# A change to a kernel

A Trainium2 kernel in raw Bass. Each change is traced through the code before it is run; then its result is given, and at the end why.

## The inputs

From the reference program:

~~~python
kernel_name = 'mk_flamingo_gated_d4_seqx_r8_63cf46'
~~~

The reference program's inputs, by name, type and shape:

~~~text
x: float32 [4, 256, 128]
ctx_1024: float32 [4, 1601, 128]
ctxb_2048x8: float32 [4, 1601, 8]
mask_1x1xSxS2_bk1: bool [1, 1, 256, 1601]
g_xattn: float32 [4]
g_ffn: float32 [4]
L0_xattn_Wq: float32 [128, 128]
L0_xattn_bq: float32 [128]
L0_xattn_Wk: float32 [128, 128]
L0_xattn_bk: float32 [128]
L0_xattn_Wv: float32 [128, 128]
L0_xattn_bv: float32 [128]
L0_xattn_Wo: float32 [128, 128]
L0_xattn_bo: float32 [128]
L0_ffn_W_fc: float32 [512, 128]
L0_ffn_ln_w: float32 [512]
L0_ffn_ln_b: float32 [512]
L0_ffn_W_proj: float32 [128, 512]
L1_xattn_q_w: float32 [128, 128]
L1_xattn_q_b: float32 [128]
L1_xattn_k_w: float32 [128, 128]
L1_xattn_k_b: float32 [128]
L1_xattn_v_w: float32 [128, 128]
L1_xattn_v_b: float32 [128]
L1_xattn_kg_w: float32 [128, 128]
L1_xattn_kg_b: float32 [128]
L1_xattn_vg_w: float32 [128, 128]
L1_xattn_vg_b: float32 [128]
L1_xattn_out_w: float32 [128, 128]
L1_xattn_out_b: float32 [128]
L1_xattn_gate: float32 []
L1_ffn_Wr: float32 [128, 8]
L1_ffn_W1: float32 [8, 128, 512]
L1_ffn_b1: float32 [8, 512]
L1_ffn_W2: float32 [8, 512, 128]
L1_ffn_b2: float32 [8, 128]
L2_xattn_wq: float32 [128, 128]
L2_xattn_wk: float32 [128, 128]
L2_xattn_wv: float32 [128, 128]
L2_xattn_wo: float32 [128, 128]
L2_ffn_w_freq_real: float32 [128, 128]
L2_ffn_w_freq_imag: float32 [128, 128]
L2_ffn_bias: float32 [128]
L3_xattn_Wq: float32 [128, 128]
L3_xattn_Wk: float32 [128, 128]
L3_xattn_Wv: float32 [128, 128]
L3_xattn_Wo: float32 [128, 128]
L3_ffn_gate_w: float32 [128, 8]
L3_ffn_gate_b: float32 [8]
L3_ffn_w1: float32 [8, 128, 256]
L3_ffn_b1: float32 [8, 256]
L3_ffn_w2: float32 [8, 256, 128]
L3_ffn_b2: float32 [8, 128]
~~~

## The kernel

This version passes the check below. Parts that the changes do not touch are left out, as marked.

~~~python
from contextlib import ExitStack
import concourse.bass as bass
from concourse import mybir
F32 = mybir.dt.float32
F16 = mybir.dt.float16
U8 = mybir.dt.uint8
ALU = mybir.AluOpType
ACT = mybir.ActivationFunctionType
AX = mybir.AxisListType
P = 128
B, S, D = 4, 256, 128
H, DH = 16, 8
S2 = 1601
TOK = B * S
LAYERS = 4
NT = TOK // P
QT = S // P
# ... lines 18 to 27 stand in the diff
MIN_MAX = -30000.0
TINY = 1e-30
PRODUCTS = ((1, 0), (0, 0), (0, 1))
WSCALE = 256.0
FULL = S2 // P
TAIL = S2 - FULL * P
KT = FULL + 1
LKT = S // P
# ... lines 36 to 45 stand in the diff
        banks[-1] = banks[-3]
    return banks
class Run:
    def __init__(self, index, layer, nk, mask, before):
# ... lines 50 to 72 stand in the diff
        return (k - (k > self.turn) if first else par + 1 + k) % 2
    def pieces(self, first=False):
        return [(k, None if k == self.turn else k - (k > self.turn)) for k in range(self.uses) if not (first and k == self.turn)]
def runs():
    out = []
    for layer, nk, mask in ((0, S2, False), (1, S, False), (1, S2, False), (2, S2, False), (3, S2, True)):
        out.append(Run(len(out), layer, nk, mask, out[-1] if out else None))
# ... lines 80 to 86 stand in the diff
SQUARE = [("L0_xattn_Wq", 0), ("L0_xattn_Wk", 0), ("L0_xattn_Wv", 0), ("L0_xattn_Wo", 0),
          ("L1_xattn_q_w", 1), ("L1_xattn_k_w", 1), ("L1_xattn_v_w", 1), ("L1_xattn_kg_w", 1),
# ... lines 89 to 91 left out
SQ = {n: i for i, (n, _) in enumerate(SQUARE)}
TURNED = [i for i, (_, t) in enumerate(SQUARE) if t]
# ... lines 94 to 116 left out
def flamingo(nc, a, out):
    ctx = ExitStack()
    with ctx:
        def sb(name, shape, dt=F32):
            return ctx.enter_context(nc.sbuf_tensor(name, shape, dt))
        def sem(name):
            return ctx.enter_context(nc.semaphore(name))
# ... lines 124 to 130 left out
        ident16 = sb("ident16", [P, P], F16)
        mask_eye = sb("mask_eye", [P, P], F16)
# ... lines 133 to 140 left out
        v_all = sb("v_all", [P, B, KT, VW])
        v_loc = sb("v_loc", [P, B, LKT, VW])
        gate = sb("gate", [P, B, KT])
        gate_e = sb("gate_e", [P, B, KT])
        qf = sb("qf", [P, TOK])
        q1c = sb("q1c", [P, TOK], F16)
# ... lines 147 to 163 stand in the diff
        on_loc = sb("on_loc", [P, NT, D])
        rec = sb("rec", [P, NT, H])
# ... lines 166 to 205 left out
        hT = [m[:, :, :, :].rearrange("p a b q -> p (a b q)").rearrange("p (c n) -> p c n", c=4) for m in early_mem]
        one16 = v_loc[:, :, :, :].rearrange("p b k d -> p (b k d)").bitcast(F16)[:, 0:S2]
        masked = [m.bitcast(F16)[:, 0:2 * (S2 // 4 + 1)].rearrange("p (z n) -> p z n", z=2)
# ... lines 209 to 214 stand in the diff
        gate_in = kp2[1][:, 0:2 * B * KT * 8].bitcast(F32).rearrange("p (b k c) -> p b k c", b=B, k=KT)
        above, tied = [k2c[:, i, 0:2 * NT * E1 * E1].bitcast(F32).rearrange("p (t e j) -> p t e j", t=NT, e=E1)
                       for i in range(2)]
        lk1, lk2 = [xn[:, 4 * i:4 * i + 4, :].rearrange("p t d -> p (t d)").bitcast(F16) for i in range(2)]
        free16 = v_all[:, :, :, :].rearrange("p b k d -> p (b k d)").bitcast(F16)
# ... lines 220 to 228 left out
        pa = [ctx.enter_context(nc.psum_tensor(f"score_ring_{i}", [P, 2, 512], F32)) for i in range(2)]
        pe_ = [ctx.enter_context(nc.psum_tensor(f"exp_ring_{i}", [P, 512], F32)) for i in range(3)]
        po = ctx.enter_context(nc.psum_tensor("pv_bank", [P, 512], F32))
        PB = [pa[0][:, 0, :], pa[0][:, 1, :], pa[1][:, 0, :], pa[1][:, 1, :],
              pe_[0][:, :], pe_[1][:, :], pe_[2][:, :], po[:, :]]
        ctxT_d = dram("ctxT_d", [B, P, S2], F32)
        k_d = [dram(f"k_d{r.index}", [UNITS, P, r.nk], F16) for r in RUNS]
        q_d = [dram(f"q_d{l}", [UNITS, P, S], F16) for l in range(4)]
        ld_x, ld_w, ld_wt, ld_cols, ld_rows, ld_mask, ld_gate, ld_misc, ld_fc = [
            sem(n) for n in ("ld_x", "ld_w", "ld_wt", "ld_cols", "ld_rows", "ld_mask", "ld_gate", "ld_misc", "ld_fc")]
        consts = sem("consts")
        dconst = sem("dconst")
        padded0, padded = sem("padded0"), sem("padded")
        w_turned, w_kept = sem("w_turned"), sem("w_kept")
        prep_v = sem("prep_v")
        prep_a = sem("prep_a")
# ... lines 245 to 259 stand in the diff
        o_t, o_rec, o_inv, o_n, o_add, on_t, on_e, y_ps, y_t, x_ok = [
            sem(n) for n in ("o_t", "o_rec", "o_inv", "o_n", "o_add", "on_t", "on_e", "y_ps", "y_t", "x_ok")]
        f_up, f_act, f_st0, f_st, f_n, f_t, f_ht, f_dn, f_x = [
            sem(n) for n in ("f_up", "f_act", "f_st0", "f_st", "f_n", "f_t", "f_ht", "f_dn", "f_x")]
        r_ps, r_v, r_a, r_ct, r_cc, r_b = [sem(n) for n in ("r_ps", "r_v", "r_a", "r_ct", "r_cc", "r_b")]
        e_up, e_act, e_dn, e_acc, e_b = [sem(n) for n in ("e_up", "e_act", "e_dn", "e_acc", "e_b")]
        x_1, x_2, e_w1, e_w2, e_h2 = [sem(n) for n in ("x_1", "x_2", "e_w1", "e_w2", "e_h2")]
        stored, passed, passed_sp, passed_p = [sem(n) for n in ("stored", "passed", "passed_sp", "passed_p")]
# ... lines 268 to 274 left out
        def _(sp):
# ... lines 276 to 286 left out
            for name, k in COLS:
                src = a[name]
                if len(src.shape) == 2:
                    src = src.rearrange("e (c p) -> (e c) p", p=P)
                else:
                    src = src.rearrange("(c p) -> c p", p=P)
                sp.dma_start(cols_raw[COL[name]:COL[name] + k, :], src).then_inc(ld_cols, 16)
            for name, k in ROWS:
                if name != "zero":
                    src = a[name]
                    src = src.rearrange("(a n) -> a n", a=1) if len(src.shape) == 1 else src
# ... lines 298 to 319 left out
            def k_prep(r):
# ... lines 321 to 331 left out
                for b in range(B):
# ... lines 333 to 337 left out
                    elif b + 2 < B:
                        c_load(r, g, b + 2)
                    k_store(r, g, b)
                    if b == 1:
                        sp.wait_ge(q_out, 16 * (12 + 8 * r.layer))
                        if r.layer:
# ... lines 344 to 352 stand in the diff
                        else:
                            sp.wait_ge(k_out[0], 48 * (B // 2 * g + 1))
                        loads_start(RUNS[LOCAL] if r.layer == 1 else r)
            def c_load(r, g, b):
                n = B * g + b
                sp.wait_ge(k_ps, 4 * (n - 1))
                sp.wait_ge(v_ps, 4 * (n - 1))
                sp.dma_start(ctxT[:, b % 2, :], ctxT_d[b]).then_inc(c_ld[b % 2], 16)
            def k_store(r, g, b):
                n = B * g + b
                sp.wait_ge(k_1, 4 * (n + 1))
                for part in (0, 2):
                    sp.dma_start(split_rows(k_d[r.index], b, part), k1c[:, b % 2, 0:S2]).then_inc(k_out[b % 2], 16)
                sp.wait_ge(k_2, 4 * (n + 1))
                sp.dma_start(split_rows(k_d[r.index], b, 1), k2c[:, b % 2, 0:S2]).then_inc(k_out[b % 2], 16)
            def q_store(l):
                sp.wait_ge(q_2, 2 * (l + 1))
                for b in range(B):
                    for part, src in ((0, q1c), (1, q1c), (2, q2c))[:2 if l else 3]:
# ... lines 372 to 380 stand in the diff
                pass1(r, 0, 0)
                pass1(r, 1, 1)
                if r.u0:
# ... lines 384 to 399 stand in the diff
                        pass2(r, n + 1, 1 - par)
                unit(0, 0, first=True)
                with sp.Fori(0, (UNITS - 4) // 2) as t:
                    unit(2 * t + 1, 1)
                    unit(2 * t + 2, 0)
                unit(UNITS - 3, 1)
# ... lines 406 to 435 left out
        def _(pool):
# ... lines 437 to 450 left out
            def weights(which):
                for i, (name, turned) in which:
                    dst = wraw[:, TURNED.index(i), :] if turned else wsq[:, i, :]
# ... lines 454 to 462 left out
            def local_store():
                pool.wait_ge(lk_2, 2)
                for b in range(B):
                    rows_ = k_d[LOCAL][4 * b:4 * b + 4].rearrange("g (i r) n -> (g i) r n", r=R)
# ... lines 467 to 482 left out
            def unit_v(r):
# ... lines 484 to 488 left out
                def copy(b, g, par):
                    src = v[:, b, :, R * g:R * g + R].rearrange("p k (j d) -> p k j d", d=DH)
                    if r.layer == 0:
                        pool.tensor_tensor(vg[par][:, :, :, 0:DH], src,
                                           gate[:, b, :].unsqueeze(2).unsqueeze(3).broadcast_to([P, KT, HG, DH]),
                                           ALU.mult).then_inc(vg_ok, 1)
                    else:
                        pool.tensor_copy(vg[par][:, 0:r.kt, :, 0:DH], src).then_inc(vg_ok, 1)
                for g in range(2):
                    if r.u0:
# ... lines 499 to 509 stand in the diff
                if l:
                    pool.wait_ge(q_2, 2 * (l + 1))
                    for b in range(B):
                        pool.dma_start(
                            q_d[l][4 * b:4 * b + 4].rearrange("g (i r) n -> (g i) r n", r=R)[:, 2 * DH:3 * DH, :],
                            q2c[:, b * S:b * S + S]).then_inc(q_out2, 16)
                if l == 1:
                    local_store()
                if l == 0:
                    weights([w for w in enumerate(SQUARE) if w[1][1]])
                    pool.wait_ge(dconst, 4)
                    for r in RUNS[1:]:
                        for b in range(B):
# ... lines 523 to 528 stand in the diff
                        unit_v(r)
                if l == 1:
                    pool.wait_ge(o_n, NT * 3)
                    pool.tensor_tensor(on[:, :, :], on[:, :, :], on_loc[:, :, :], ALU.add).then_inc(o_add, 1)
# ... lines 533 to 545 left out
        def _(act):
# ... lines 547 to 553 left out
            def spread_vectors():
# ... lines 555 to 559 left out
                act.activation(spread[:, 512:NROW], PB[2][:, 0:NROW - 512], ACT.Copy).then_inc(prep_a, 1)
# ... lines 561 to 563 left out
            def weights():
                for m in range(0, len(TURNED), 4):
                    k = min(4, len(TURNED) - m)
# ... lines 567 to 572 stand in the diff
                act.activation(wfcT[:, :], PB[7], ACT.Copy).then_inc(prep_a, 1)
                act.wait_ge(prep_p, 5)
                act.activation(wprT[:, :, :], PB[4].rearrange("p (c d) -> p c d", c=4), ACT.Copy).then_inc(prep_a, 1)
                act.wait_ge(prep_p, 6)
                act.activation(a12[:, :, :], PB[5][:, 0:2 * D].rearrange("p (k d) -> p k d", k=2), ACT.Copy
                               ).then_inc(prep_a, 1)
                act.wait_ge(prep_p, 7)
                act.activation(mfreq[:, :], PB[6][:, 0:D], ACT.Copy, scale=1.0 / D).then_inc(prep_a, 1)
# ... lines 581 to 592 left out
            def k_split(r):
                g = r.ctx
                w = S2 // 4
                for b in range(B):
# ... lines 597 to 604 left out
                    for c in range(4):
                        lo = c * w + min(c, 1)
# ... lines 607 to 609 left out
                    for c in range(0 if BV[r.index] else 4):
                        k = 4 if c < 3 else 1
                        pr = P if c < 3 else TAIL
# ... lines 613 to 623 left out
            def local_split():
                for m in range(2):
                    act.wait_ge(lk_ps, m + 1)
                    act.activation(lk1[:, m * 512:m * 512 + 512], PB[2 + m], ACT.Identity,
# ... lines 628 to 647 stand in the diff
                    unit(2 * t + 1, 1)
                    unit(2 * t + 2, 0)
                unit(UNITS - 1, 1)
                evac(UNITS - 1)
            def post(l):
                for m in range(2):
                    act.wait_ge(on_t, 2 * l + m + 1)
                    act.activation(onT[:, m * 512:m * 512 + 512], PB[4 + m], ACT.Copy).then_inc(on_e, 1)
# ... lines 656 to 712 left out
        def _(dve):
            dve.memset(cols_raw[:, :], 0.0).then_inc(dconst, 1)
            dve.memset(rows[0:1, :], 0.0).then_inc(dconst, 1)
# ... lines 716 to 725 stand in the diff
                dve.tensor_reduce(wabs[:, 1:2], wpr_raw[:, :], AX.X, ALU.add, apply_absolute_value=True).then_inc(prep_w, 1)
                dve.wait_ge(prep_p0, 1)
                half = 0.5 / (HID0 * D)
                dve.tensor_scalar(whalf[:, 0, :], PB[7][:, 0:2], half, 0.5e-6, ALU.mult, ALU.add).then_inc(prep_w, 1)
                dve.wait_ge(prep_w, 3)
                dve.tensor_scalar(whalf[:, 1, :], whalf[:, 0, :], -1.0, None, ALU.mult).then_inc(prep_w, 1)
# ... lines 732 to 739 left out
                dve.tensor_reduce(gate[:, :, :], gate_in[:, :, :, :], AX.X, ALU.add, apply_absolute_value=True
                                  ).then_inc(prep_v, 1)
                dve.wait_ge(prep_a, 6)
                dve.tensor_scalar(gate_e[:, :, :], gate_e[:, :, :], 1.0, None, ALU.add).then_inc(prep_v, 1)
                dve.wait_ge(prep_v, 2)
                dve.reciprocal(gate[:, :, :], gate_e[:, :, :]).then_inc(prep_v, 1)
                dve.tensor_scalar(lgate[:, 1:2], lgate[:, 0:1], 1.0, None, ALU.add).then_inc(prep_v, 1)
                dve.wait_ge(prep_v, 4)
# ... lines 748 to 761 stand in the diff
            dve.wait_ge(ld_x, 16)
# ... lines 763 to 776 left out
            def k_split(r):
                g = r.ctx
                w = S2 // 4
                for b in range(B):
# ... lines 781 to 785 left out
                    for c in range(4):
                        lo = c * w + min(c, 1)
# ... lines 788 to 792 left out
                    for c in range(4 if BV[r.index] else 0):
                        k = 4 if c < 3 else 1
                        pr = P if c < 3 else TAIL
# ... lines 796 to 811 left out
            def local_split():
                dve.wait_ge(padded, 16 * B * (len(RUNS) - 1))
                for m in range(2):
                    sl = slice(m * 512, m * 512 + 512)
                    dve.wait_ge(lk_1, m + 1)
                    dve.scalar_tensor_tensor(out=lk2[:, sl], in0=PB[2 + m], scalar=col(BK[LOCAL]),
                                             in1=lk1[:, sl], op0=ALU.add, op1=ALU.subtract).then_inc(lk_2, 1)
                for m in range(2):
                    dve.wait_ge(lk_ps, 3 + m)
                    dve.tensor_tensor(v_loc[:, 2 * m:2 * m + 2, :, :],
                                      PB[4 + m].rearrange("p (b k d) -> p b k d", b=2, k=2),
# ... lines 823 to 877 stand in the diff
                for m in range(0, NT, 4):
                    for T in range(m, m + 4):
                        dve.wait_ge(o_t, NT * r.index + T + 1)
                        dve.tensor_scalar(rec0[:, T, :], bank(T)[:, :, DH], TINY, None, ALU.max).then_inc(o_rec, 1)
# ... lines 882 to 979 left out
            def experts(which, hid):
# ... lines 981 to 996 left out
                def add(e, hf):
# ... lines 998 to 1059 left out
        def _(pe):
# ... lines 1061 to 1063 left out
            def ctx_turn(b):
                pe.wait_ge(ctx_in[b % 2], 32 * (b // 2 + 1))
                for m in range(4):
# ... lines 1067 to 1070 left out
                    for k in range(4 * m, min(4 * m + 4, KT)):
                        pr = P if k < FULL else TAIL
# ... lines 1073 to 1084 left out
            def weights():
                pe.wait_ge(k_2, 8)
                pe.wait_ge(v_ok, 8)
                pe.wait_ge(ld_wt, 16 * len(TURNED))
                for m in range(len(TURNED)):
# ... lines 1090 to 1095 stand in the diff
                for c in range(4):
                    ins = pe.transpose(PB[7][:, c * P:c * P + P], tern[:, 0, c * D:c * D + D], ident[:, :])
# ... lines 1098 to 1105 left out
                pe.matmul(PB[5][:, D:2 * D], wfreq[:, 1, :], C_, start=True, stop=False)
                pe.matmul(PB[5][:, D:2 * D], wfreq[:, 0, :], N_, start=False, stop=True).then_inc(prep_p, 1)
# ... lines 1108 to 1114 stand in the diff
                    ins = pe.transpose(PB[T // 4][:, (T % 4) * P:(T % 4) * P + P], xn[:, T, :], ident[:, :])
                    if T % 4 == 3:
                        ins.then_inc(ln_t, 1)
            def kv(r):
                g = r.ctx
                w = S2 // 4
                pe.wait_ge(q_f, 2 * (r.layer + 1))
                for b in range(B):
# ... lines 1123 to 1131 left out
                    for c in range(4):
                        if b:
                            pe.wait_ge(k_2, 4 * (n - 1) + c + 1)
                        lo = c * w + min(c, 1)
                        pe.matmul(PB[c][:, 0:w + (c == 0)], sq(WK[r.index]), ctxT[:, b % 2, lo:lo + w + (c == 0)],
                                  start=True, stop=True).then_inc(k_ps, 1)
                    for c in range(4):
                        if b:
                            pe.wait_ge(v_ok, 4 * (n - 1) + c + 1)
                        for k in range(4 * c, min(4 * c + 4, KT)):
                            pr = P if k < FULL else TAIL
# ... lines 1143 to 1152 left out
            def local_kv():
# ... lines 1154 to 1160 left out
                                        sq(WV[LOCAL]), start=True, stop=True)
                    ins.then_inc(lk_ps, 1)
# ... lines 1163 to 1217 stand in the diff
                    if ahead == "unit":
                        todo += [None] * r.pause + [(2, k) for k in range(r.ahead)]
                    elif ahead:
                        todo += [None]
# ... lines 1222 to 1245 stand in the diff
                for k in range(r.ahead):
                    piece(1, 1, k)
                unit(0, 0, prev=False)
                with pe.Fori(0, UNITS // 2 - 2) as t:
                    unit(2 * t + 1, 1)
                    unit(2 * t + 2, 0)
# ... lines 1252 to 1258 stand in the diff
                pe.wait_ge(o_ok, FREE_PV + r.u0 + (tiles[-1] // QT + 1) * HG)
                for T in tiles:
                    b, qt = T // QT, T % QT
# ... lines 1262 to 1416 left out
~~~

## The check

Each version is built for the chip and then run in the instruction-level simulator with its race detector on. The run must end, and the outputs must be finite and agree with the reference within bounds. A version can fail by a data race, a semaphore race, a deadlock, NaN or inf, wrong values, a read of memory that it has not written, or a refusal by the build. The simulator fills memory that was never written with NaN and refuses most reads of bytes that still belong to an earlier tile.

## Change 1, to the kernel above

~~~diff
--- before.py
+++ after.py
@@ -18,10 +18,9 @@
 HG = 4
 UNITS = B * H // HG
 PAUSE = 2
-PAIRS = HG // 2
 R = 32
 KQ = 3 * DH
-KM = KQ + 2
+KM = KQ + 1
 SCALE = 1.0 / DH ** 0.5
 LN_EPS = 1e-5
 BIG = 60000.0
@@ -36,10 +35,10 @@
 VW = D
 E1, HID0, HID1, HID3 = 8, 512, 512, 256
 def chunk_cols(nk):
+    w = S2 // 4
     if nk == S2:
-        w = S2 // 4
-        return [(0, w + 1, 2), (2 * w + 1, w, 2)]
-    return [(0, nk, 1)]
+        return [(0, w + 1), (w + 1, w), (2 * w + 1, w), (3 * w + 1, w)]
+    return [(0, nk)]
 def ring(n, size):
     banks = [f % size for f in range(n)]
     if banks[-1] == banks[0]:
@@ -50,23 +49,35 @@
         self.index, self.layer, self.nk, self.mask = index, layer, nk, mask
         self.ctx = {0: 0, 2: 1, 3: 2, 4: 3}.get(index)
         self.local = nk == S
-        self.turn, self.ahead = (2, 9) if self.local else (3, 7)
+        self.turn, self.ahead = (2, 5) if self.local else (3, 7)
         self.pause = 0 if self.local else PAUSE
         self.tail, self.gap = (3, 2) if self.local else (16, 6)
         self.chunks = chunk_cols(nk)
         self.kt = (nk + P - 1) // P
-        self.fills = PAIRS * self.kt
-        self.c = QT * HG * len(self.chunks)
+        self.np = (self.kt + 1) // 2
+        self.fills = HG * self.np
+        self.c = QT * HG * len(self.chunks) // 2
         self.uses = self.c + 1
         self.banks = ring(2 * self.fills, 3)
         self.u0 = before.u0 + UNITS if before else 0
         self.use0 = before.use0 + UNITS * before.uses if before else 0
         self.fill0 = before.fill0 + UNITS * before.fills if before else 0
-        self.step0 = before.step0 + UNITS * before.kt if before else 0
+        self.step0 = before.step0 + UNITS * before.np if before else 0
     def keys(self, s):
         return min(P, self.nk - s * P)
+    def tiles(self, sp):
+        return range(2 * sp, min(2 * sp + 2, self.kt))
+    def banks_of(self, j):
+        n = len(self.chunks)
+        if self.mask:
+            qt, m, i = j // (2 * HG), j // HG % 2, j % HG
+            return qt, [(i, 2 * m), (i, 2 * m + 1)]
+        qt, c, m = j // (2 * n), j // 2 % n, (j + 1) % 2
+        return qt, [(2 * m, c), (2 * m + 1, c)]
     def back(self, f):
         return next(d for d in range(1, 9) if self.banks[f - d] == self.banks[f])
+    def turn_use(self, n):
+        return self.use0 + UNITS * self.uses - 1 if isinstance(n, int) and n == UNITS - 1 else self.use(n + 1, self.turn)
     def use(self, n, k, first=False):
         return self.use0 + (k - (k > self.turn) if first else n * self.uses - 1 + k)
     def slot(self, par, k, first=False):
@@ -80,7 +91,7 @@
     return out
 RUNS = runs()
 LOCAL = 1
-IN_DMAS = 16 * (1 + HG) // 2
+IN_DMAS = 16 * 2 // 2
 FREE_SCORE, FREE_EXP, FREE_PT, FREE_PV = 2, 5, 2, 1
 FREE_UP, FREE_HID, FREE_ACC, FREE_W = 4, 3, 8, 4
 ROUTE_V = [(3, 12, 0), (15, 24, 12)]
@@ -147,17 +158,17 @@
         q2c = sb("q2c", [P, TOK], F16)
         kp1 = [sb(f"kp1_{i}", [P, S2 + 1], F16) for i in range(2)]
         kp2 = [sb(f"kp2_{i}", [P, S2 + 1], F16) for i in range(2)]
-        qp1 = [sb(f"qp1_{i}", [P, HG, S], F16) for i in range(2)]
-        qp2 = [sb(f"qp2_{i}", [P, HG, S], F16) for i in range(2)]
+        qp1 = [sb(f"qp1_{i}", [P, S], F16) for i in range(2)]
+        qp2 = [sb(f"qp2_{i}", [P, S], F16) for i in range(2)]
+        zero16 = sb("zero16", [P, S], F16)
         vg = [sb(f"vg_{i}", [P, KT, HG, R]) for i in range(2)]
         early_mem = [sb(f"early_{i}", [P, 2, HG, S]) for i in range(2)]
-        pt = [m[:, 0, :, :] for m in early_mem]
-        mx = [sb(f"mx_{i}", [P, QT * HG, 2]) for i in range(2)]
+        pt = [m[:, :, :, :].rearrange("p a b q -> p (a b q)").rearrange("p (h s q) -> p h s q", h=HG, s=2)
+              for m in early_mem]
+        mx = [sb(f"mx_{i}", [P, 4, QT * HG]) for i in range(2)]
         nm = [sb(f"nm_{i}", [P, QT, HG]) for i in range(2)]
-        nmc = [sb(f"nmc_{i}", [P, QT, HG]) for i in range(2)]
-        m16 = [sb(f"m16_{i}", [P, QT, 2, HG], F16) for i in range(2)]
-        ms = [sb(f"ms_{i}", [2 * HG, S], F16) for i in range(2)]
-        mask01 = sb("mask01", [P, QT, S2], F16)
+        m16 = [sb(f"m16_{i}", [P, QT, P], F16) for i in range(2)]
+        maskT = sb("maskT", [P, KT + 1, S], F16)
         mask_add = sb("mask_add", [P, QT, 4, S2 // 4 + 1], F16)
         o_all = sb("o_all", [P, UNITS, S])
         on = sb("on", [P, NT, D])
@@ -209,6 +220,7 @@
                   for m in (wfcT[:, :], wprT[:, :, :].rearrange("p c d -> p (c d)"))]
         ctx_raw = o_all[:, :, :].rearrange("p u q -> p (u q)")[:, 0:2 * KT * D].rearrange(
             "p (b k d) -> p b k d", b=2, d=D)
+        mask01 = [m[:, :, :].rearrange("p t d -> p (t d)").bitcast(F16)[:, 0:S2] for m in (on, on_loc)]
         mask8 = kp1[1][:, 0:S2].bitcast(U8).rearrange("p (t n) -> p t n", t=QT)
         wfc_raw = kp1[0][:, 0:2 * HID0].bitcast(F32).rearrange("p (c d) -> p c d", d=D)
         wpr_raw = kp2[0][:, 0:2 * HID0].bitcast(F32)
@@ -245,15 +257,15 @@
         prep_p = sem("prep_p")
         ctx_t, ctx_e = sem("ctx_t"), sem("ctx_e")
         prep_w, prep_p0, f_ve, f_rs, r_acc = [sem(n) for n in ("prep_w", "prep_p0", "f_ve", "f_rs", "r_acc")]
-        ctx_in, ctx_out, c_ld, k_out, in1, in2, m_in, e_w = [
-            [sem(f"{n}_{i}") for i in range(2)] for n in ("ctx_in", "ctx_out", "c_ld", "k_out", "in1", "in2", "m_in", "e_w")]
+        ctx_in, ctx_out, c_ld, k_out, in1, in2, e_w = [
+            [sem(f"{n}_{i}") for i in range(2)] for n in ("ctx_in", "ctx_out", "c_ld", "k_out", "in1", "in2", "e_w")]
+        mask_t, mask_e, prep_m, q_zero = sem("mask_t"), sem("mask_e"), sem("prep_m"), sem("q_zero")
         ln_st, ln_mv, ln_ve, ln_rs, ln_xn, ln_t, ln_xt = [
             sem(n) for n in ("ln_st", "ln_mv", "ln_ve", "ln_rs", "ln_xn", "ln_t", "ln_xt")]
         q_ps, q_f, q_1, q_2, q_out, q_out2 = [sem(n) for n in ("q_ps", "q_f", "q_1", "q_2", "q_out", "q_out2")]
         k_ps, v_ps, k_1, k_2, v_ok = [sem(n) for n in ("k_ps", "v_ps", "k_1", "k_2", "v_ok")]
         lk_ps, lk_1, lk_2, lk_out, lv_ok = [sem(n) for n in ("lk_ps", "lk_1", "lk_2", "lk_out", "lv_ok")]
         score, score_free = sem("score"), sem("score_free")
-        q_kept = sem("q_kept")
         mx_done, m_ok = sem("mx_done"), sem("m_ok")
         fill, exped = sem("fill"), sem("exped")
         pv, o_ok, vg_ok = sem("pv"), sem("o_ok"), sem("vg_ok")
@@ -344,9 +356,9 @@
                             sp.wait_ge(q_out2, 16 * 4 * r.layer)
                         if r.layer == 0:
                             sp.wait_ge(padded0, 16 * B)
-                            sp.wait_ge(dconst, 7)
+                            sp.wait_ge(q_zero, 16 * B * LAYERS)
                             sp.wait_ge(prep_w, 10)
-                            sp.wait_ge(prep_v, 11)
+                            sp.wait_ge(prep_v, 10)
                         if r.layer == 1:
                             sp.wait_ge(padded, 16 * B * (len(RUNS) - 1))
                             sp.wait_ge(lk_out, 16 * 12)
@@ -372,9 +384,7 @@
                         sp.dma_start(split_rows(q_d[l], b, part), src[:, b * S:b * S + S]).then_inc(q_out, 16)
             def pass1(r, n, par):
                 sp.dma_start(kp1[par][:, 0:r.nk], k_d[r.index][n]).then_inc(in1[par], 16)
-                for i in range(HG):
-                    sp.dma_start(qp1[par][R * i:R * i + KQ, i, :], q_d[r.layer][n, R * i:R * i + KQ, :]
-                                 ).then_inc(in1[par], 16)
+                sp.dma_start(qp1[par][:, :], q_d[r.layer][n]).then_inc(in1[par], 16)
             def pass2(r, n, par):
                 sp.dma_start(kp2[par][:, 0:r.nk], k_d[r.index][n]).then_inc(in2[par], 16)
             def loads_start(r):
@@ -384,16 +394,11 @@
                     sp.wait_ge(fill, r.fill0)
                 pass2(r, 0, 0)
             def loads(r):
-                def maxima(n, par):
-                    sp.dma_start(qp2[par][KQ:KQ + 2, :, :], ms[par][:, :]).then_inc(m_in[par], 16)
                 def unit(n, par, p1=True, p2=True, first=False):
-                    sp.wait_ge(q_kept, r.u0 + n + 1)
+                    sp.wait_ge(score_free, FREE_SCORE + r.turn_use(n) + 1)
                     sp.sem_inc(passed_sp, 1)
                     if p1:
                         pass1(r, n + 2, par)
-                    sp.wait_ge(score_free, FREE_SCORE + (r.use(n + 1, r.turn) if p2 else
-                                                         r.use0 + UNITS * r.uses - 1) + 1)
-                    maxima(n, par)
                     if p2:
                         if not first:
                             sp.wait_ge(fill, r.fill0 + n * r.fills)
@@ -499,11 +504,11 @@
                         pool.wait_ge(pv, FREE_PT + r.step0)
                     copy(0, g, g)
                 for g in range(2, 4):
-                    pool.wait_ge(pv, FREE_PT + r.step0 + (g - 1) * r.kt)
+                    pool.wait_ge(pv, FREE_PT + r.step0 + (g - 1) * r.np)
                     copy(0, g, g % 2)
                 with pool.Fori(1, B) as b:
                     for g in range(4):
-                        pool.wait_ge(pv, FREE_PT + r.step0 + (4 * b + g - 1) * r.kt)
+                        pool.wait_ge(pv, FREE_PT + r.step0 + (4 * b + g - 1) * r.np)
                         copy(b, g, g % 2)
             for l in range(LAYERS):
                 norm(ln_at(l, 0))
@@ -523,6 +528,11 @@
                             pool.dma_start(
                                 k_d[r.index][4 * b:4 * b + 4].rearrange("g (i r) n -> (g i) r n", r=R)[:, KQ:R, :],
                                 one16[:, 0:r.nk]).then_inc(padded, 16)
+                    pool.wait_ge(dconst, 6)
+                    for q in q_d:
+                        for b in range(B):
+                            pool.dma_start(q[4 * b:4 * b + 4].rearrange("g (i r) n -> (g i) r n", r=R)[:, KQ:R, :],
+                                           zero16[:, :]).then_inc(q_zero, 16)
                     pool.wait_ge(prep_v, 3)
                 for r in RUNS:
                     if r.layer == l:
@@ -567,6 +577,13 @@
                     act.wait_ge(w_turned, m // 4 + 1)
                     act.activation(wsq[:, TURNED[m]:TURNED[m] + k, :], PB[m // 4][:, 0:k * D].rearrange(
                         "p (k d) -> p k d", k=k), ACT.Copy).then_inc(w_kept, 1)
+                for m in range((KT + 1) // 2):
+                    k = min(2, KT - 2 * m)
+                    pr = P if k == 2 else TAIL
+                    act.wait_ge(mask_t, m + 1)
+                    act.activation(maskT[0:pr, 2 * m:2 * m + k, :],
+                                   PB[m % 4].bitcast(F16)[0:pr, 0:k * S].rearrange("p (k q) -> p k q", q=S), ACT.Copy
+                                   ).then_inc(mask_e, 1)
                 act.wait_ge(prep_v, 1)
                 act.activation(gate_e[:, :, :], gate[:, :, :], ACT.Exp, scale=-10.0 / 8, bias=1.0).then_inc(prep_a, 1)
                 act.wait_ge(prep_p, 4)
@@ -628,20 +645,21 @@
                                    bias=col(BK[LOCAL])).then_inc(lk_1, 1)
             def attention(r):
                 def evac(n):
-                    act.wait_ge(pv, FREE_PT + r.step0 + (n + 1) * r.kt)
+                    act.wait_ge(pv, FREE_PT + r.step0 + (n + 1) * r.np)
                     act.activation(o_all[:, n, :], po[:, 0:S], ACT.Copy).then_inc(o_ok, 1)
                 def unit(n, par, prev=True):
-                    for s in range(r.kt):
-                        g = (par * r.kt + s) % 2
-                        rows_ = r.keys(s)
-                        act.wait_ge(pv, FREE_PT - 1 + r.step0 + n * r.kt + s)
-                        for h in range(PAIRS):
-                            act.wait_ge(fill, r.fill0 + n * r.fills + PAIRS * s + h + 1)
-                            bank = pe_[r.banks[par * r.fills + PAIRS * s + h]]
-                            act.activation(pt[g][0:rows_, 2 * h:2 * h + 2, :],
-                                           bank[0:rows_, :].rearrange("p (i q) -> p i q", q=S),
+                    for sp_ in range(r.np):
+                        g = (par * r.np + sp_) % 2
+                        two = len(r.tiles(sp_))
+                        rows_ = r.keys(2 * sp_)
+                        act.wait_ge(pv, FREE_PT - 1 + r.step0 + n * r.np + sp_)
+                        for h in range(HG):
+                            act.wait_ge(fill, r.fill0 + n * r.fills + HG * sp_ + h + 1)
+                            bank = pe_[r.banks[par * r.fills + HG * sp_ + h]]
+                            act.activation(pt[g][0:rows_, h, 0:two, :],
+                                           bank[0:rows_, 0:two * S].rearrange("p (s q) -> p s q", q=S),
                                            ACT.Exp).then_inc(exped, 1)
-                        if s == 0 and prev:
+                        if sp_ == 0 and prev:
                             evac(n - 1)
                 unit(0, 0, prev=False)
                 with act.Fori(0, UNITS // 2 - 1) as t:
@@ -716,10 +734,16 @@
             dve.memset(gate_in[:, :, :, :], 0.0).then_inc(dconst, 1)
             dve.memset(one16[:, :], 1.0).then_inc(dconst, 1)
             dve.memset(v_all[:, :, FULL, :], 0.0).then_inc(dconst, 1)
-            for m in qp1:
+            dve.memset(zero16[:, :], 0.0).then_inc(dconst, 1)
+            for m in m16:
                 dve.memset(m[:, :, :], 0.0).then_inc(dconst, 1)
+            def mask_cast():
+                dve.wait_ge(ld_mask, 16)
+                for qt in range(QT):
+                    dve.tensor_copy(mask01[qt], mask8[:, qt, :]).then_inc(prep_m, 1)
             def weights():
-                dve.wait_ge(dconst, 5)
+                mask_cast()
+                dve.wait_ge(dconst, 8)
                 dve.wait_ge(ld_fc, 32)
                 dve.tensor_reduce(wabs[:, 0:1], wfc_raw[:, :, :].rearrange("p c d -> p (c d)"), AX.X, ALU.add,
                                   apply_absolute_value=True).then_inc(prep_w, 1)
@@ -748,14 +772,10 @@
                 dve.reciprocal(lgate[:, 0:1], lgate[:, 1:2]).then_inc(prep_v, 1)
                 dve.wait_ge(prep_v, 5)
                 dve.tensor_scalar(lgate[:, 2:3], lgate[:, 0:1], -1.0, 1.0, ALU.mult, ALU.add).then_inc(prep_v, 1)
-                dve.wait_ge(ld_mask, 16)
-                dve.tensor_copy(mask01[:, :, :], mask8[:, :, :]).then_inc(prep_v, 1)
-                for c, (lo, w, nb) in enumerate(chunk_cols(S2)):
-                    for z in range(nb):
-                        at = lo + z * (S2 // 4)
-                        dve.tensor_scalar(mask_add[:, :, 2 * c + z, 0:w], mask8[:, :, at:at + w], -BIG, None, ALU.mult
-                                          ).then_inc(prep_v, 1)
-                dve.wait_ge(prep_v, 11)
+                for c, (lo, w) in enumerate(chunk_cols(S2)):
+                    dve.tensor_scalar(mask_add[:, :, c, 0:w], mask8[:, :, lo:lo + w], -BIG, None, ALU.mult
+                                      ).then_inc(prep_v, 1)
+                dve.wait_ge(prep_v, 10)
             dve.sem_inc(score_free, FREE_SCORE)
             dve.sem_inc(e_acc, FREE_ACC)
             dve.sem_inc(e_w2, FREE_W)
@@ -823,55 +843,53 @@
                                       row(BV[LOCAL], D).unsqueeze(1).unsqueeze(1).broadcast_to([P, 2, 2, D]),
                                       ALU.add).then_inc(lv_ok, 4)
             def attention(r):
-                cpt = len(r.chunks)
+                parts = 2 if r.mask else len(r.chunks)
                 def piece(n, par, k, j, first):
-                    qt, c, i = j // (cpt * HG), j // HG % cpt, j % HG
-                    lo, w, nb = r.chunks[c]
-                    src = pa[r.slot(par, k, first)][:, 0:nb, 0:w]
-                    dst = mx[par][:, qt * HG + i, c:c + 1]
+                    qt, ((i, c), _) = r.banks_of(j)
+                    w = r.chunks[c][1]
+                    src = pa[r.slot(par, k, first)][:, :, 0:w]
                     dve.wait_ge(score, r.use(n, k, first) + 1)
                     if r.mask:
+                        dst = mx[par][:, c // 2, qt * HG + i:qt * HG + i + 1]
                         dve.wait_ge(score_free, r.use(n, k, first) + (k != r.turn + 1))
                         dve.sem_inc(passed, 1)
                         dve.tensor_tensor_reduce(
                             out=masked[j % 2][:, :, 0:w], in0=src,
-                            in1=mask_add[:, qt, 2 * c:2 * c + 2, 0:w],
+                            in1=mask_add[:, qt, c:c + 2, 0:w],
                             scale=1.0, scalar=-3.0e38, op0=ALU.add, op1=ALU.max,
                             accum_out=dst).then_inc(score_free, 1)
                     else:
-                        dve.tensor_reduce(dst, src, AX.XY, ALU.max).then_inc(score_free, 1)
-                def split_maxima(n, par, first):
+                        dve.tensor_reduce(mx[par][:, c, qt * HG + i:qt * HG + i + 2], src, AX.X, ALU.max
+                                          ).then_inc(score_free, 1)
+                def keep_maxima(n, par, first):
+                    largest = mx[par][:, 0:parts, :].rearrange("p c j -> p j c")
+                    rows_ = m16[par][:, :, :].rearrange("p q (i r) -> p q i r", r=R)[:, :, :, KQ]
                     dve.wait_ge(score_free, FREE_SCORE + r.use(n, r.uses - 1, first) + 1)
-                    dve.tensor_reduce(nm[par][:, :, :].rearrange("p q i -> p (q i)"), mx[par][:, :, 0:cpt], AX.X,
-                                      ALU.max, negate=True).then_inc(mx_done, 1)
-                    dve.wait_ge(mx_done, 2 * (r.u0 + n) + 1)
-                    dve.tensor_scalar(nmc[par][:, :, :], nm[par][:, :, :], -MIN_MAX if r.mask else 3.0e38, None,
-                                      ALU.min).then_inc(mx_done, 1)
-                    dve.wait_ge(mx_done, 2 * (r.u0 + n) + 2)
-                    dve.tensor_copy(m16[par][:, :, 0, :], nmc[par][:, :, :]).then_inc(m_ok, 1)
-                    dve.wait_ge(m_ok, 2 * (r.u0 + n) + 1)
-                    dve.tensor_tensor(m16[par][:, :, 1, :], nmc[par][:, :, :], m16[par][:, :, 0, :],
-                                      ALU.subtract).then_inc(m_ok, 1)
-                def keep_rows(par, slot, use):
+                    if r.mask:
+                        dve.tensor_reduce(nm[par][:, :, :].rearrange("p q i -> p (q i)"), largest, AX.X, ALU.max,
+                                          negate=True).then_inc(mx_done, 1)
+                        dve.wait_ge(mx_done, n + 1)
+                        dve.tensor_scalar(rows_, nm[par][:, :, :], -MIN_MAX, None, ALU.min).then_inc(m_ok, 1)
+                    else:
+                        dve.tensor_reduce(rows_, largest.rearrange("p (q i) c -> p q i c", q=QT), AX.X, ALU.max,
+                                          negate=True).then_inc(m_ok, 1)
+                def shift_rows(par, slot, use):
                     dve.wait_ge(score, use + 1)
-                    dve.tensor_copy(ms[par][:, :], pa[slot][:, 0, :].bitcast(F16)[0:2 * HG, 0:S]
-                                    ).then_inc(score_free, 1)
+                    dve.tensor_tensor(qp2[par][:, :], pa[slot][:, 0, :].bitcast(F16)[:, 0:S], qp1[par][:, :], ALU.add
+                                      ).then_inc(score_free, 1)
                 def unit(n, par, first=False):
                     for k, j in r.pieces(first):
                         if j is None:
-                            keep_rows(1 - par, r.slot(par, k), r.use(n, k))
+                            shift_rows(1 - par, r.slot(par, k), r.use(n, k))
                         else:
                             piece(n, par, k, j, first)
-                    split_maxima(n, par, first)
-                    if r.local:
-                        dve.wait_ge(fill, r.fill0 + (n - 1) * r.fills)
-                    dve.tensor_copy(qp2[par][:, :, :], qp1[par][:, :, :]).then_inc(q_kept, 1)
+                    keep_maxima(n, par, first)
                 unit(0, 0, first=True)
                 with dve.Fori(0, UNITS // 2 - 1) as t:
                     unit(2 * t + 1, 1)
                     unit(2 * t + 2, 0)
                 unit(UNITS - 1, 1)
-                keep_rows(1, 1, r.use0 + UNITS * r.uses - 1)
+                shift_rows(1, 1, r.use0 + UNITS * r.uses - 1)
             def heads_out(r):
                 dst = on_loc if r.local else on
                 bank = lambda T: PB[T % 4].rearrange("p (h c) -> p h c", c=R)
@@ -1090,6 +1108,18 @@
                     ins = pe.transpose(PB[m // 4][:, (m % 4) * D:(m % 4) * D + D], wraw[:, m, :], ident[:, :])
                     if m % 4 == 3 or m == len(TURNED) - 1:
                         ins.then_inc(w_turned, 1)
+                pe.wait_ge(prep_m, QT)
+                for m in range((KT + 1) // 2):
+                    pe.wait_ge(w_kept, min(4, m + 1))
+                    if m >= 4:
+                        pe.wait_ge(mask_e, m - 3)
+                    for z in range(min(2, KT - 2 * m)):
+                        s = 2 * m + z
+                        pr = min(P, S2 - s * P)
+                        for qt in range(QT):
+                            ins = pe.transpose(PB[m % 4].bitcast(F16)[0:pr, z * S + qt * P:z * S + qt * P + P],
+                                               mask01[qt][:, s * P:s * P + pr], ident16[:, :])
+                    ins.then_inc(mask_t, 1)
                 pe.wait_ge(prep_w, 2)
                 pe.matmul(PB[7][:, 0:2], ones[:, :], wabs[:, :], start=True, stop=True).then_inc(prep_p0, 1)
                 pe.wait_ge(prep_w, 10)
@@ -1108,7 +1138,7 @@
                 pe.wait_ge(prep_a, 9)
                 pe.matmul(PB[6][:, 0:D], a12[:, 0, :], C_, start=True, stop=False)
                 pe.matmul(PB[6][:, 0:D], a12[:, 1, :], N_, start=False, stop=True).then_inc(prep_p, 1)
-                pe.wait_ge(w_kept, 4)
+                pe.wait_ge(mask_e, (KT + 1) // 2)
             def normT(s):
                 for T in range(NT):
                     pe.wait_ge(ln_xn, NT * s + T + 1)
@@ -1163,55 +1193,56 @@
                 pe.wait_ge(lk_2, 2)
                 pe.wait_ge(lv_ok, NT)
             def attention(r):
-                cpt = len(r.chunks)
                 def turn(par, slot, use):
                     pe.wait_ge(score_free, use + FREE_SCORE - 1)
                     for qt in range(QT):
-                        ins = pe.transpose(pa[slot][:, 0, :].bitcast(F16)[0:2 * HG, qt * P:qt * P + P],
-                                           m16[par][:, qt, :, :].rearrange("p a i -> p (a i)"), ident16[:, :])
+                        ins = pe.transpose(pa[slot][:, 0, :].bitcast(F16)[:, qt * P:qt * P + P], m16[par][:, qt, :],
+                                           ident16[:, :])
                     ins.then_inc(score, 1)
                 def piece(n, par, k, first=False):
                     use, slot = r.use(n, k, first), r.slot(par, k, first)
                     if k == r.turn:
-                        pe.wait_ge(m_ok, 2 * (r.u0 + n))
+                        pe.wait_ge(m_ok, r.u0 + n)
                         turn(1 - par, slot, use)
                         return
                     j = k - (k > r.turn)
                     pe.wait_ge(score_free, use + FREE_SCORE - 1)
                     if k == 0:
                         pe.wait_ge(in1[par], IN_DMAS * (r.u0 + n - par + 2))
-                    qt, c, i = j // (cpt * HG), j // HG % cpt, j % HG
-                    lo, w, nb = r.chunks[c]
-                    for z in range(nb):
-                        at = lo + z * (S2 // 4)
-                        ins = pe.matmul(pa[slot][:, z, 0:w], qp1[par][:, i, qt * P:qt * P + P],
-                                        kp1[par][:, at:at + w], start=True, stop=True)
+                    qt, banks = r.banks_of(j)
+                    for z, (i, c) in enumerate(banks):
+                        at, w = r.chunks[c]
+                        ins = pe.matmul(pa[slot][:, z, 0:w], qp1[par][R * i:R * i + KQ, qt * P:qt * P + P],
+                                        kp1[par][R * i:R * i + KQ, at:at + w], start=True, stop=True)
                     ins.then_inc(score, 1)
-                def fills(n, par, s, h):
-                    f = par * r.fills + PAIRS * s + h
-                    pe.wait_ge(exped, FREE_EXP + r.fill0 + n * r.fills + PAIRS * s + h - r.back(f) + 1)
-                    if s == 0 and h == 0:
+                def fills(n, par, sp_, h):
+                    f = par * r.fills + HG * sp_ + h
+                    pe.wait_ge(exped, FREE_EXP + r.fill0 + n * r.fills + HG * sp_ + h - r.back(f) + 1)
+                    if sp_ == 0 and h == 0:
                         pe.wait_ge(in2[par], 8 * (r.u0 + n - par + 2))
-                        pe.wait_ge(m_in[par], 8 * (r.u0 + n - par + 2))
-                    bank, rows_ = pe_[r.banks[f]], r.keys(s)
-                    ins = pe.matmul(bank[0:rows_, :], kp2[par][:, s * P:s * P + rows_],
-                                    qp2[par][:, 2 * h:2 * h + 2, :], start=True, stop=True, skip_group_check=r.mask)
+                        pe.wait_ge(score_free, FREE_SCORE + r.turn_use(n) + 1)
+                    bank, rows_ = pe_[r.banks[f]], r.keys(2 * sp_)
+                    two = len(r.tiles(sp_))
                     if r.mask:
-                        for qt in range(QT):
-                            ins = pe.matmul(bank[0:rows_, :].rearrange("p (i q) -> p i q", q=S)[:, :, qt * P:qt * P + P],
-                                            mask01[:, qt, s * P:s * P + rows_],
-                                            mask_eye[:, :].unsqueeze(1).broadcast_to([P, 2, P]),
-                                            start=False, stop=True, skip_group_check=True)
+                        pe.matmul(bank[0:rows_, 0:two * S], mask_eye[0:rows_, 0:rows_],
+                                  maskT[0:rows_, 2 * sp_:2 * sp_ + two, :].rearrange("p k q -> p (k q)"),
+                                  start=True, stop=False, skip_group_check=True)
+                    for z, s in enumerate(r.tiles(sp_)):
+                        ins = pe.matmul(bank[0:rows_, z * S:z * S + S], kp2[par][R * h:R * h + KM, s * P:s * P + rows_],
+                                        qp2[par][R * h:R * h + KM, :], start=not r.mask, stop=True,
+                                        skip_group_check=r.mask)
                     ins.then_inc(fill, 1)
-                def product(n, par, s):
-                    if s == 0:
+                def product(n, par, sp_):
+                    if sp_ == 0:
                         pe.wait_ge(vg_ok, r.u0 + n + 1)
                         pe.wait_ge(o_ok, r.u0 + n + 1)
-                    pe.wait_ge(exped, FREE_EXP + r.fill0 + n * r.fills + PAIRS * (s + 1))
-                    g, rows_ = (par * r.kt + s) % 2, r.keys(s)
-                    for j in range(HG):
-                        ins = pe.matmul(po[R * j:R * j + R, 0:S], vg[par][0:rows_, s, j, :], pt[g][0:rows_, j, :],
-                                        start=(s == 0), stop=(s == r.kt - 1))
+                    pe.wait_ge(exped, FREE_EXP + r.fill0 + n * r.fills + HG * (sp_ + 1))
+                    g = (par * r.np + sp_) % 2
+                    for z, s in enumerate(r.tiles(sp_)):
+                        rows_ = r.keys(s)
+                        for j in range(HG):
+                            ins = pe.matmul(po[R * j:R * j + R, 0:S], vg[par][0:rows_, s, j, :], pt[g][0:rows_, j, z, :],
+                                            start=(s == 0), stop=(s == r.kt - 1))
                     ins.then_inc(pv, 1)
                 def unit(n, par, prev=True, ahead="unit"):
                     todo = [(1, k) for k in range(r.ahead, r.uses)] if ahead else []
@@ -1222,24 +1253,24 @@
                     total, given = len(todo), 0
                     if ahead == "rest":
                         total = len(todo) * r.fills // r.tail
-                    for s in range(r.kt):
-                        for h in range(PAIRS):
-                            fills(n, par, s, h)
-                            while given < min(len(todo), (PAIRS * s + h + 1) * total // r.fills):
+                    for sp_ in range(r.np):
+                        for h in range(HG):
+                            fills(n, par, sp_, h)
+                            while given < min(len(todo), (HG * sp_ + h + 1) * total // r.fills):
                                 if todo[given]:
                                     d, k = todo[given]
                                     piece(n + d, (par + d) % 2, k)
-                                elif ahead == "rest" and PAIRS * s + h >= r.fills - r.gap:
-                                    pe.wait_ge(m_ok, 2 * (r.u0 + UNITS))
+                                elif ahead == "rest" and HG * sp_ + h >= r.fills - r.gap:
+                                    pe.wait_ge(m_ok, r.u0 + UNITS)
                                     turn(1, 1, r.use0 + UNITS * r.uses - 1)
                                 elif ahead == "rest":
                                     break
                                 given += 1
-                        if s:
-                            product(n, par, s - 1)
+                        if sp_:
+                            product(n, par, sp_ - 1)
                         elif prev:
-                            product(n - 1, 1 - par, r.kt - 1)
-                        if ahead is None and s == r.kt // 2:
+                            product(n - 1, 1 - par, r.np - 1)
+                        if ahead is None and sp_ == r.np // 2:
                             heads_out(r, range(0, NT // 2))
                 for k, _ in r.pieces(first=True):
                     piece(0, 0, k, first=True)
@@ -1252,7 +1283,7 @@
                 unit(UNITS - 3, 1)
                 unit(UNITS - 2, 0, ahead="rest")
                 unit(UNITS - 1, 1, ahead=None)
-                product(UNITS - 1, 1, r.kt - 1)
+                product(UNITS - 1, 1, r.np - 1)
             def heads_out(r, tiles):
                 if tiles[0] == 0:
                     pe.wait_ge(score_free, FREE_SCORE + r.use0 + UNITS * r.uses)
~~~

### Trace

1. The hunks, in order.
 - Constants: `PAIRS` goes and `KM` becomes 25. `chunk_cols(S2)` becomes (0,401), (401,400), (801,400), (1201,400).
 - `Run`: `np`, `fills`, `c`, `tiles`, `banks_of`, `turn_use`; `IN_DMAS` = 16.
 - Buffers: `qp1`/`qp2` become [P,S]. `zero16` and `maskT` are new. `pt`, `mx` and `m16` change shape, `ms` and `nmc` go, and `mask01` now lies over `on`/`on_loc`.
 - Semaphores: `mask_t`, `mask_e`, `prep_m`, `q_zero` arrive; `q_kept`, `m_in` go.
 - SP: `prep_v` 10, a `q_zero` wait, one q load per unit, and the `turn_use` wait.
 - Pool: `step0` is counted by `np`, and q_d is padded with zeros.
 - ACT: `maskT` copies, and exp over pairs of key tiles.
 - DVE: memsets, `mask_cast`, `mask_add` per chunk, pieces, `keep_maxima`, `shift_rows`.
 - PE: mask transposes; 24- and 25-row matmuls at partition 32i.

2. Startup counts. The DVE memsets are `cols_raw`, `rows`, `gate_in`, `one16`, `v_all` (5), `zero16` (6) and two `m16` (8). Pool waits for 6 before reading `zero16`, and DVE waits for 8. `prep_v` has six increments before the mask and four after, so 10 is exact. `q_zero` gets 4 layers × 4 × 16 = 256, which equals `16 * B * LAYERS`.

3. Does the full `qp1` load read unwritten DRAM? Each group of 32 rows of q_d has 24 rows from the three products and rows 24 to 31 from `zero16`. SP waits for `q_zero` at layer 0 before `loads_start`, so all 128 rows exist. One unit adds 32 to `in1[par]`. Unit 0 waits for 16·2 = 32, and unit 2 for 64.

4. Mask transposes. KT = 13 gives seven groups. Groups 0 to 3 wait for `w_kept` 1 to 4 on banks 0 to 3; groups 4 to 6 wait for `mask_e` 1 to 3, which free banks 0 to 2. The last has one tile with pr = 65. ACT drains all `wsq` groups first, then the masks, and PE issues in that order, so there is no cycle here. `mask01[qt]` needs 1601 of the 2048 fp16 in `on`. Lines that place the `ld_mask` load and set up `ident16` are left out, so no claim is made on them.

5. The shift path. `keep_maxima` writes column 32i+24 of `m16`, the rest being zero. PE waits `m_ok, r.u0 + n` and transposes, and row 32i+24 receives the negated maximum. `shift_rows` adds `qp1`, whose row there is zero. The `kp2` rows from 24 are ones, so a 25-row contraction applies the shift. One fp16 shift for every key of a query cancels in the softmax. Its inputs are one PSUM and one SBUF tensor, within the PSUM limit on VectorE operands.

6. Can `shift_rows` overwrite `qp2` while older fills read it? The turn for unit n+1 is issued inside PE's unit n, after the fills of n-1, which used the same `qp2`. The Trainium skill's page "TensorE: Matmul & The Clock Gate" states that MATMULs complete in program order, so `score` follows those reads. The next `qp1` load waits for `score_free` at `turn_use(n)`, which `shift_rows` itself raises. Fills wait for that same value. For unit 15 it is use0+16·uses-1, matching the final `shift_rows`.

7. Row tiles. The skill's PSUM page forbids different row tiles in one bank at once. In an unmasked piece heads 2m and 2m+1 go to z = 0 and 1, separate banks of `pa`. In a fill both key tiles use head h alone. In the masked fill the full-array `mask_eye` matmul shares rows with the following head tile. Bank reuse waits for `exped`. The accumulation starts once per bank, and the two halves add onto disjoint columns.

8. Unmasked pieces: n = 4, 16 pieces. j = 0 gives qt 0, c 0, heads 2 and 3; j = 1 heads 0 and 1; j = 15 gives qt 1, c 3, heads 0 and 1. Both banks hold the same chunk c, so width `w` suits both: 401 for c = 0, else 400. In the local run there are four pieces of width 256.

9. Masked pieces: do both banks have one width? `banks_of` returns `[(i, 2 * m), (i, 2 * m + 1)]`. At j = 0: qt 0, m 0, i 0, chunks 0 and 1. PE writes `pa[slot][:, 0, 0:401]` and `pa[slot][:, 1, 0:400]`. DVE takes `w = r.chunks[c][1]` with c = 0, hence 401, and reads `pa[slot][:, :, 0:w]`. Column 400 of bank 1 is not written by this piece; earlier runs' c = 0 pieces left a finite old score there.

10. The other input is `mask_add[:, qt, c:c + 2, 0:w]`, that is rows 0 and 1, columns 0 to 400. Its writer is `mask_add[:, :, c, 0:w]` with w = 401 for c = 0 and w = 400 for c = 1. Who writes `mask_add[:, :, 1, 400]`? The old loop used width 401 for z = 0 and z = 1 of its first chunk and did fill it. The new loop stops at 399. None of the eight DVE memsets covers it, and `mask_add` is its own `sb` allocation. So that column is unwritten in each partition and each qt.

11. When is it met? In run 4 (layer 3, mask true), at the first piece, j = 0, and again for j = 1 to 3 and 8 to 11. For m = 1 both widths are 400, and nothing beyond is read.

12. Remaining places. `pt` takes `HG * 2 * S` = 2048 fp32, the size of one `early_mem`. Exp of the last pair uses 65 rows and one tile, as PE writes it. Products count `np` steps, matching the `pv` waits in Pool and ACT. `tensor_reduce` max into fp16 is not a sum; the skill does not say that the builder objects.

13. Weighing. The unwritten column of `mask_add` is read on every schedule, unless an unseen line fills it, which the old widths did not require. The old PSUM column is finite and could only raise a shift. The unwritten read comes first. The forecast is a read of never-written memory in the masked run.

Verdict before the run: it reads memory that it has not written, or goes out of bounds (chance of passing: 6 in 100).

### Result

The version read memory that it had not written, or went out of bounds.

~~~text
RuntimeError: Attempt to read data for sbuf tensor mask_add (id: 48) accessed memory that's partially uninitialized
~~~

## Trying a fix

Steps 9 to 11 found this: `mask_add` in the message is read by the masked piece at row 1, column 400, which the `w` of `chunk_cols` leaves unwritten. A repair must give both chunks one width. Doing so in `chunk_cols` also gives the PSUM column a fresh score; a memset of `mask_add` would not.

~~~diff
--- before.py
+++ after.py
@@ -38,5 +38,5 @@
     w = S2 // 4
     if nk == S2:
-        return [(0, w + 1), (w + 1, w), (2 * w + 1, w), (3 * w + 1, w)]
+        return [(0, w + 1), (w + 1, w + 1), (2 * w + 1, w), (3 * w + 1, w)]
     return [(0, nk)]
 def ring(n, size):
~~~

Chunk 1 becomes columns 401 to 801, so the mask loop and PE both fill 401 columns for it. Key 801 is scored twice, which cannot change a maximum. The width fits the 401 columns of `mask_add` and `masked` and the 512 of a bank, and no count changes. The risk is a second fault in the masked fills, which the stop came before. Their waits and shapes look consistent, so a pass is likely. Chance of passing: 84 in 100.

The patched version passed the check.

The run confirms that equal widths for chunks 0 and 1 clear the unwritten read, and that the masked run then ends with values in bounds; a chip run was not made. The patch cures the fault, adds no order and keeps all of the change. It gives up only one column scored twice in chunk 1, in masked and unmasked runs alike. The try's "must give both chunks one width" is too strict: two DVE reads, each with the width of its own chunk, would also touch only written bytes.

## Why change 1 failed

The rule is that most SBUF reads may not include bytes that nothing wrote, this VectorE read among them; here one read spans two rows that were written with different widths. Before the change both rows of the first pair were written with width 401, overlapping at key 400, which protected the read.

By the code a chip could be harmed too: leftover SBUF bytes, added to an old value left in the bank, enter the maximum that shifts every score of that query and head. How bad the output would be depends on those bytes; not run.

The trace in hindsight. The forecast before the run was right. Steps 9 and 10 decided it, and step 11's list, j = 0 to 3 and 8 to 11, recounts correctly.

Step 7 passes over the last pair, where `rows_` is 65: `mask_eye[0:rows_, 0:rows_]` then names partitions 0 to 64 only, while head 3's operands start at partition 96. Whether the two share rows there rests on the size of the array tile that 65 rows take, which the step does not work out. The patched version keeps that form.

The stale PSUM column of step 9 was a second fault, which the message does not name; the patched version lacks it, since PE then writes 401 columns in bank 1. For slot 0, its content is likely not an old score of the earlier runs: `normT`, likely called for each layer, transposes `xn` over all 512 columns of `PB[1]`, and `PB[1]` is `pa[0][:, 1, :]`, so a later value would have replaced the score there before the masked run. Step 4 left the `ld_mask` load and `ident16` to unseen lines.

To carry over. When a chunk table is split so that chunks of unequal width are still read in pairs by one instruction, check that the shared width does not exceed what was written for each member, in both the PSUM bank and the companion table.
